# A change to a kernel

A Trainium2 kernel in raw Bass. Each change is traced through the code before it is run; then its result is given, and at the end why.

## The inputs

From the reference program:

~~~python
kernel_name = 'mk_xattn_ffn_d2_seqx_r8_188b6d'
~~~

The reference program's inputs, by name, type and shape:

~~~text
x: float32 [4, 256, 256]
itok_BxS_13_99985: int32 [4, 256]
ctx_2048: float32 [4, 256, 256]
L0_ffn_Wq: float32 [256, 256]
L0_ffn_Wk: float32 [256, 256]
L0_ffn_Wv: float32 [256, 256]
L0_ffn_Wo: float32 [256, 256]
L0_ffn_w_ln1: float32 [256]
L0_ffn_w_ln2: float32 [256]
L0_ffn_Wr: float32 [8, 256]
L0_ffn_Wg: float32 [8, 512, 256]
L0_ffn_Wu: float32 [8, 512, 256]
L0_ffn_Wd: float32 [8, 256, 512]
L1_xattn_w: float32 [256]
L1_xattn_u: float32 [256]
L1_ffn_w1: float32 [1024, 256]
L1_ffn_w2: float32 [256, 1024]
~~~

## The kernel

This version passes the check below. Parts that the changes do not touch are left out, as marked.

~~~python
# ... lines 1 to 7 stand in the diff
    I32 = mybir.dt.int32
    U32 = mybir.dt.uint32
    ALU = mybir.AluOpType
    ACT = mybir.ActivationFunctionType
    AX = mybir.AxisListType.X
    P = 128
    D = 256
    KC = D // P
    N = x.shape[0]
    NT = N // P
    B = 4
    S = N // B
    TB = S // P
    NE_A = ctx_t.shape[1]
    H = 16
    HD = D // H
    NE = wexp.shape[0]
    INTER = 512
    IC = INTER // P
    WE = wexp.shape[2]
    NSLOT = (2 * N + NE * (P - 1)) // P
    NSE = NSLOT + NSLOT % 2
    F1 = w1_t.shape[2]
# ... lines 31 to 35 left out
    with ctx:
        base = ctx.enter_context(ExitStack())
        def sb(scope, name, shape, dt=F):
            return scope.enter_context(nc.sbuf_tensor(name, shape, dt))
        def sem(name):
            return ctx.enter_context(nc.semaphore(name))
# ... lines 42 to 44 left out
        h_t = sb(base, "h_t", [P, KC, N])
        wqkv = sb(base, "wqkv", [P, KC, 3 * D])
        wo = sb(base, "wo", [P, KC, D])
        wr = sb(base, "wr", [P, KC, NE])
        w1q = sb(base, "w1q", [P, KC, F1], BF)
        w2q = sb(base, "w2q", [P, FC, D], BF)
        ident = sb(base, "ident", [P, P])
        ident_b = sb(base, "ident_b", [P, P], BF)
        earlier = sb(base, "earlier", [P, P], BF)
# ... lines 54 to 57 left out
        iota_p = sb(base, "iota_p", [P, P])
        iota_e = sb(base, "iota_e", [P, NT, NE])
        thresh = sb(base, "thresh", [P, NE, NT])
# ... lines 61 to 66 stand in the diff
        w_row = sb(base, "w_row", [KC, P])
        t_row = sb(base, "t_row", [KC, KC, S])
        w_neg = sb(base, "w_neg", [P, KC])
# ... lines 70 to 77 left out
        rs = sb(base, "rs", [P, 5, NT])
        rs_tmp = sb(base, "rs_tmp", [P, 5, NT, 3])
        rs_b = sb(base, "rs_b", [P, NT, 2])
        logit = sb(base, "logit", [P, NT, NE])
        top8 = sb(base, "top8", [P, NT, 8])
        top8i = sb(base, "top8i", [P, NT, 8], U32)
        gate = sb(base, "gate", [P, 4, NT])
# ... lines 85 to 115 left out
        hc = sb(base, "hc", [P, 2, D])
# ... lines 117 to 144 left out
        q_pack1 = sb(scope_b, "q_pack1", [P, H // 2, S], R)
        k_pack1 = sb(scope_b, "k_pack1", [P, H // 2, S], R)
        E_sb = sb(scope_b, "E_sb", [P, E_RING, 3 * P])
        v_aug = sb(scope_b, "v_aug", [P, 2, TB, H, 2 * HD])
        junk = sb(scope_b, "junk", [P, 4, 3 * P], BF)
        negmax = sb(scope_b, "negmax", [P, 2, TB, H])
        negmax_t = sb(scope_b, "negmax_t", [H, S], R)
# ... lines 152 to 154 left out
        q_pack0 = sb(scope_b, "q_pack0", [P, H // 2, S], R)
        k_pack0 = sb(scope_b, "k_pack0", [P, H // 2, S], R)
        q_pack = (q_pack0, q_pack2, q_pack1, q_pack0)
        k_pack = (k_pack0, k_pack2, k_pack1, k_pack0)
        scope_e = ExitStack()
        o_t = sb(scope_e, "o_t", [P, H // 4, S])
# ... lines 161 to 167 stand in the diff
        slot_oh = sb(scope_m, "slot_oh", [P, 2, NT, P], R)
        slot_eq = sb(scope_m, "slot_eq", [P, 2, NT, NSE])
        slot_val = sb(scope_m, "slot_val", [P, 2, NT, NSE], R)
# ... lines 171 to 186 left out
        p_st = sb(scope_c, "p_st", [P, B, KC, S + 1])
        q_st = sb(scope_c, "q_st", [P, B, KC, S + 1])
        e_now = sb(scope_c, "e_now", [P, 2, KC, S])
        e_v = sb(scope_c, "e_v", [P, 2, KC, S])
# ... lines 191 to 202 left out
        bank = [ctx.enter_context(nc.psum_tensor(f"bank{i}", [P, 512], F)) for i in range(8)]
        qk_dram = nc.dram_tensor("qk_dram", (B, 2, 2, P, KC * S), F, kind="Internal").ap()
# ... lines 205 to 207 left out
        in_small = sem("in_small")
# ... lines 209 to 215 left out
        dve_chain = sem("dve_chain")
        act_chain = sem("act_chain")
        stats_in = [sem(f"stats_in{i}") for i in range(5)]
        rstd_in = [sem(f"rstd_in{i}") for i in range(5)]
        ctx_hi_in = sem("ctx_hi_in")
        ctx_lo_in = sem("ctx_lo_in")
        w_abs_in = sem("w_abs_in")
        w_tot = sem("w_tot")
# ... lines 224 to 229 stand in the diff
        a_lo_in = sem("a_lo_in")
        a_up = sem("a_up")
        a_u_in = sem("a_u_in")
# ... lines 233 to 236 left out
        a_lo2_in = sem("a_lo2_in")
# ... lines 238 to 249 left out
        parts_out = [sem(f"parts_out{b}") for b in range(B)]
        pack_in = [sem(f"pack_in{b}") for b in range(B)]
# ... lines 252 to 257 left out
        nm_row = sem("nm_row")
        nm_in = [sem(f"nm_in{b}") for b in range(B)]
# ... lines 260 to 263 left out
        ep_ot = sem("ep_ot")
        ep_h = sem("ep_h")
        ep_ht = sem("ep_ht")
# ... lines 267 to 274 stand in the diff
        xn_out = [sem(f"xn_out{i}") for i in range(2)]
        gate_d = sem("gate_d")
        gate_e = sem("gate_e")
# ... lines 278 to 325 left out
        NP = B * H // 2
        HP = H // 2
        LEAD = 12
        NM_AT = {(b + 1) * HP - LEAD + 1: b for b in range(1, B)}
        P_AT = {1: 6, 3: 7}
# ... lines 331 to 337 stand in the diff
            return bank[0:2] if r < LEAD and r % 2 == 0 else bank[2:4]
        def row_bank_free(r):
            return 2 * (r - 1) if r < LEAD else 2 * r
        def where(n):
            return n // H, n % H
        def ep_batch(m, at):
            b, hp = m // HP, m % HP
            return b - 1 if b >= 1 and hp == at else None
        def quad_at(m):
            g = m // 2 - 1
            return g if m % 2 == 0 and 0 <= g < NP // 2 else None
        KEY_BANK = [4, 5, 7, 3]
# ... lines 350 to 355 stand in the diff
        def _(sp):
            xv = x.rearrange("(i p) d -> p i d", p=P)
            sp.dma_start(x_sb[:, 0:2, :], xv[:, 0:2, :]).then_inc(in_x[0], 16)
# ... lines 359 to 365 stand in the diff
            sp.dma_start(wr[:, :, :], wr_t.rearrange("(k p) n -> p k n", p=P)).then_inc(in_attn_w, 16)
            sp.dma_start(w1_raw.rearrange("p (k n) -> p k n", k=KC), w1_t.rearrange("k p n -> p k n")).then_inc(in_ffn_w, 16)
            sp.dma_start(w2_raw.rearrange("p (k n) -> p k n", k=FC), w2_t.rearrange("k p n -> p k n")).then_inc(in_ffn_w, 16)
            def load_expert(e):
                r = e % RING
                sp.dma_start(we_lo[:, r * WE:(r + 1) * WE].bitcast(F), wexp[e]).then_inc(in_expert[r], 16)
            for e in range(RING - 1):
                load_expert(e)
            def load_pack(b):
# ... lines 375 to 379 left out
                for qk, pack, order in ((0, q_pack, (0, 1, 0)), (1, k_pack, (0, 0, 1))):
                    for odd in range(2):
                        for c, part in enumerate(order):
                            r0 = 64 * odd + HD * c
                            src = qk_dram[b, qk, part].rearrange("(o d c) (k n) -> o d (c k) n", o=2, d=HD, k=KC)[odd]
                            sp.dma_start(pack[b][r0:r0 + HD, :, :].bitcast(F), src).then_inc(pack_in[b], 16)
# ... lines 386 to 390 left out
            def store_max(b):
                sp.wait_ge(nm_row, b + 1)
# ... lines 393 to 395 left out
            def store_x2(i):
                sp.wait_ge(ep_xn, i + 1)
                sp.dma_start(xn_dram[i * P:(i + 1) * P, :], x2_n[:, i % 2, :]).then_inc(xn_out[i % 2], 16)
# ... lines 399 to 429 left out
        def _(pool):
            g = nc.gpsimd
            chain = [0]
            def link(ins):
                chain[0] += 1
                ins.then_inc(pool_chain, 1)
                pool.wait_ge(pool_chain, chain[0])
            def rsqrt(kind, i):
                pool.wait_ge(stats_in[kind], i + 1)
# ... lines 439 to 442 left out
            g.affine_select(out=ident[:, :], in_=ident[:, :], compare_op=ALU.not_equal, fill=1.0,
# ... lines 444 to 466 left out
            link(g.iota(t_row[:, :, :], pattern=[[0, KC], [1, S]], base=0, channel_multiplier=0,
                        allow_small_or_imprecise_dtypes=True))
            g.affine_select(out=t_row[:, :, :], in_=t_row[:, :, :], compare_op=ALU.not_equal, fill=0.0,
                            base=-1, pattern=[[1, KC], [0, S]], channel_multiplier=1)
# ... lines 471 to 477 left out
            link(g.affine_select(out=causal[:, P:2 * P], in_=causal[:, P:2 * P], compare_op=ALU.is_ge,
                                 fill=-BIG, base=0, pattern=[[-1, P]], channel_multiplier=1))
            pool.sem_inc(consts, 1)
# ... lines 481 to 490 stand in the diff
                g.tensor_tensor(x_sb[:, i, :], x_sb[:, i, :], a_y[:, i % 2, 1, :], ALU.add).then_inc(a_x, 1)
                pool.wait_ge(stats_in[1], i + 1)
                g.tensor_scalar(rs_tmp[:, 1, i, 0:1], mv[:, 1, i, 1:2], EPS, 1.0, ALU.add, ALU.mult)
                link(g.tensor_scalar(rs_tmp[:, 1, i, 1:2], mv[:, 1, i, 1:2], 1.0 + EPS, EPS * EPS, ALU.mult, ALU.add))
                g.tensor_tensor(rs_b[:, i, :], rs_tmp[:, 1, i, 0:2], neghalf[:, :], ALU.pow).then_inc(rstd_in[1], 1)
            pool.wait_ge(a_down, 2 * NT)
            pool.wait_ge(stats_in[1], NT)
# ... lines 498 to 500 left out
            def split_expert(e):
# ... lines 502 to 505 left out
                link(g.tensor_scalar(hi, lo.bitcast(F), 1.0, 0.0, ALU.mult, ALU.add))
                g.tensor_tensor(lo, lo.bitcast(F), hi.bitcast(F), ALU.subtract).then_inc(split_done, 1)
            for m in range(NP + HP):
                bt = ep_batch(m, EP_WO)
                if bt is not None:
                    tiles = slice(bt * TB, (bt + 1) * TB)
                    pool.wait_ge(stats_in[2], TB * (bt + 1))
                    link(g.tensor_scalar(rs_tmp[:, 2, tiles, 1], rs_tmp[:, 2, tiles, 1], EPS, 1.0, ALU.add, ALU.mult))
                    g.tensor_tensor(rs[:, 2, tiles], rs_tmp[:, 2, tiles, 1], neghalf[:, :], ALU.pow).then_inc(rstd_in[2], 1)
# ... lines 515 to 525 left out
            pool.wait_ge(stats_in[2], NT)
            for i in range(NT):
                g.tensor_tensor(x_sb[:, i, :], x_sb[:, i, :], res[:, i, :], ALU.add).then_inc(x12_in, 1)
# ... lines 529 to 531 left out
            def gather(i):
                if i >= YB:
                    pool.wait_ge(stats_in[3], i - YB + 1)
# ... lines 535 to 538 left out
            def c_times_v(b):
# ... lines 540 to 542 left out
                if b >= 2:
                    pool.wait_ge(c_ytr, TB * (b - 1))
                g.tensor_tensor(e_v[:, b % 2, :, :], e, values_of(b), ALU.mult).then_inc(c_ev, 1)
            def d_round_h(i):
                pool.wait_ge(d_inv_h, i + 1)
                h = q_h[:, i % H_BUF, :]
                g.tensor_scalar(h, h, q_inv[:, i, 0:1], MAGIC, ALU.mult, ALU.add).then_inc(d_hr, 1)
            def d_round_g(i):
                pool.wait_ge(d_inv_g, i + 1)
                g.tensor_scalar(q_g[:, i % 3, :], q_g[:, i % 3, :], q_inv[:, i, 1:2], MAGIC,
                                ALU.mult, ALU.add).then_inc(d_gr, 1)
# ... lines 554 to 577 left out
        def _(act):
            a = nc.scalar
            act.wait_ge(in_ctx, 16)
            for k in range(KC):
                a.activation(ctx_hi[:, k, :], ctx_sb[:, k, :], ACT.Copy).then_inc(ctx_hi_in, 1)
            def a_first(i):
# ... lines 584 to 586 left out
                a.activation(a_hi[:, i % 2, :, :].rearrange("p k n -> p (k n)"), bank[4][:, 0:D],
                             ACT.Copy).then_inc(a_hi_in, 1)
            def a_share(i):
# ... lines 590 to 592 left out
                a.activation(a_u[:, i % 2, :], bank[0][:, 0:D], ACT.Copy, scale=emask[:, 0, i:i + 1]).then_inc(a_u0, 1)
# ... lines 594 to 601 left out
            def b_turned(i):
                act.wait_ge(b_tr, i + 1)
                a.activation(h_t[:, :, i * P:(i + 1) * P], bank[6][:, 0:D].rearrange("p (k n) -> p k n", k=KC),
                             ACT.Copy).then_inc(b_ht, 1)
            def b_high(m):
# ... lines 607 to 610 left out
                a.activation(qk_parts[:, qk, 0, :, :], bank[7][:, :].rearrange("p (k n) -> p k n", k=KC),
                             ACT.Copy, scale=(HD ** -0.5 if qk == 0 else 1.0)).then_inc(b_hi, 1)
# ... lines 613 to 616 left out
            for i in range(NT):
# ... lines 618 to 624 left out
                a.activation(a_acthi[:, i % 2, :, :].rearrange("p k n -> p (k n)"), bank[5][:, 0:D],
                             ACT.Copy).then_inc(a_hi2_in, 1)
# ... lines 627 to 635 left out
            def v_copy(b):
# ... lines 637 to 641 left out
                a.activation(v_aug[:, b % 2, :, :, 0:HD],
                             bank[EP_X][:, :].rearrange("p (t h d) -> p t h d", t=TB, h=H), ACT.Copy).then_inc(b_vaug, 1)
            def nm_copy(b):
                act.wait_ge(nm_tr, b + 1)
# ... lines 646 to 651 stand in the diff
            for m in range(NP + HP):
                b, hp = m // HP, m % HP
                if m < NP:
# ... lines 655 to 662 left out
                    b_high(P_AT[m])
                bt = ep_batch(m, EP_HT)
                if bt is not None:
# ... lines 666 to 676 stand in the diff
                    v_copy(b + 1)
                gidx = quad_at(m)
                if gidx is not None:
# ... lines 680 to 682 left out
                    a.activation(o_t[:, gidx % 4, :], bank[6][:, 0:S], ACT.Copy).then_inc(o_copied, 1)
            act.wait_ge(gate_d, 1)
            a.activation(gate[:, 1, :], gate[:, 0, :], ACT.Exp).then_inc(gate_e, 1)
            def m_xhigh(s):
# ... lines 687 to 689 left out
                a.activation(xg_hi[:, s % 2, :, :].rearrange("p k n -> p (k n)"), bank[0][:, 0:D],
                             ACT.Copy).then_inc(m_xhi, 1)
# ... lines 692 to 694 left out
            def m_ahigh(s):
                act.wait_ge(m_at, s + 1)
                a.activation(act_hi[:, s % 2, :, :].rearrange("p k n -> p (k n)"), bank[5][:, :],
                             ACT.Copy).then_inc(m_ahi, 1)
            def m_result(s):
# ... lines 700 to 702 left out
                a.activation(y_sb[:, s % 2, :], bank[6 + s % 2][:, 0:D], ACT.Copy).then_inc(m_yc, 1)
# ... lines 704 to 717 left out
            a.activation(p_st[:, :, :, 0:1], ctx_sb[:, :, :].rearrange("p k (b t) -> p b k t", b=B)[:, :, :, 0:1],
                         ACT.Copy, scale=Q_FIRST).then_inc(c_first, 1)
            a.activation(q_st[:, :, :, 0:1], ctx_sb[:, :, :].rearrange("p k (b t) -> p b k t", b=B)[:, :, :, 0:1],
                         ACT.Copy, scale=0.0, bias=Q_FIRST).then_inc(c_first, 1)
            def c_exp(b):
                act.wait_ge(c_tr, TB * (b + 1))
                if b >= 2:
                    act.wait_ge(c_ytr, TB * (b - 1))
# ... lines 726 to 731 left out
            def c_divide(i):
                act.wait_ge(c_ytr, i + 1)
                if i >= 2:
                    act.wait_ge(stats_in[4], i - 1)
# ... lines 736 to 749 left out
            def d_h_copy(i):
# ... lines 751 to 753 left out
                a.activation(q_ht[:, i % 2, :, :].rearrange("p k n -> p (k n)"), bank[6][:, 0:D],
                             ACT.Copy, bias=-MAGIC).then_inc(d_htc, 1)
# ... lines 756 to 763 left out
            def d_g_copy(i):
# ... lines 765 to 767 left out
                for c in range(2):
                    last = a.activation(q_gt[:, i % 2, 4 * c:4 * c + 4, :].rearrange("p k n -> p (k n)"),
                                        bank[4 + c][:, :], ACT.Copy, bias=-MAGIC)
# ... lines 771 to 780 left out
        def _(dve):
            v = nc.vector
            chain = [0]
            def link(ins):
                chain[0] += 1
                ins.then_inc(dve_chain, 1)
                dve.wait_ge(dve_chain, chain[0])
            def stats(kind, i, src):
                link(v.bn_stats(stat6[:, i % 2, :], src))
                v.bn_aggr(mv[:, kind, i, :], stat6[:, i % 2, :]).then_inc(stats_in[kind], 1)
            def normalise(dst, kind, i, src, factor=None):
                return v.tensor_scalar(dst, src, mv[:, kind, i, 0:1],
                                       rs[:, kind, i:i + 1] if factor is None else factor,
                                       ALU.subtract, ALU.mult)
# ... lines 795 to 803 left out
                a_norm(i)
            dve.wait_ge(in_ctx, 16)
            for k in range(KC):
# ... lines 807 to 813 stand in the diff
            link(last)
            v.tensor_scalar(emask[:, 0, :], ge[:, 0, :], -1.0, 1.0, ALU.mult, ALU.add)
            v.tensor_tensor(emask[:, 1, :], ge[:, 0, :], ge[:, 1, :], ALU.subtract)
            v.tensor_tensor(emask[:, 2, :], ge[:, 1, :], ge[:, 2, :], ALU.subtract)
            v.tensor_copy(emask[:, 3, :], ge[:, 2, :]).then_inc(emask_in, 1)
            v.tensor_scalar(w_neg[:, :], decay_sb[:, :], 0.0, None, ALU.min)
            v.scalar_tensor_tensor(e_bias[:, :], decay_sb[:, :], 0.0, bonus_sb[:, :], ALU.max, ALU.add)
            v.tensor_scalar(w_row[:, :], w_row[:, :], -1.0, 0.0, ALU.mult, ALU.min).then_inc(wkv_row, 1)
            dve.wait_ge(emask_in, 1)
            dve.wait_ge(in_x[1], 16)
            def a_low(i):
                dve.wait_ge(a_hi_in, i + 1)
                v.tensor_tensor(a_lo[:, i % 2, :, :].rearrange("p k n -> p (k n)"), bank[4][:, 0:D],
                                a_hi[:, i % 2, :, :].rearrange("p k n -> p (k n)").bitcast(F), ALU.subtract)\
                    .then_inc(a_lo_in, 1)
            def a_select(i):
# ... lines 830 to 832 left out
                for e in range(1, NE_A):
                    last = v.scalar_tensor_tensor(u, bank[e // 2][:, (e % 2) * D:(e % 2 + 1) * D],
                                                  emask[:, e, i:i + 1], u, ALU.mult, ALU.add)
# ... lines 836 to 838 left out
            def a_gate(i):
# ... lines 840 to 842 left out
                v.tensor_tensor(a_act[:, i % 2, :], a_sig[:, i % 2, :], a_u[:, i % 2, :], ALU.mult)\
                    .then_inc(a_act_in, 1)
            def a_low2(i):
                dve.wait_ge(a_hi2_in, i + 1)
                v.tensor_tensor(a_actlo[:, i % 2, :, :].rearrange("p k n -> p (k n)"), bank[5][:, 0:D],
                                a_acthi[:, i % 2, :, :].rearrange("p k n -> p (k n)").bitcast(F), ALU.subtract)\
                    .then_inc(a_lo2_in, 1)
# ... lines 850 to 860 left out
            def b_norm(i):
# ... lines 862 to 865 left out
                normalise(xn_b[:, i % 2, :], 1, i, x_sb[:, i, :], rs_b[:, i, 1:2]).then_inc(b_xn, 1)
            def b_low(m):
                qk = m % 2
                dve.wait_ge(b_hi, m + 1)
                v.scalar_tensor_tensor(qk_parts[:, qk, 1, :, :], bank[7][:, :].rearrange("p (k n) -> p k n", k=KC),
                                       HD ** -0.5 if qk == 0 else 1.0, qk_parts[:, qk, 0, :, :].bitcast(F),
                                       ALU.mult, ALU.subtract).then_inc(b_lo, 1)
            def quantise(step):
                j = step // 3
                raw, dst = ((w1_raw, w1q), (w2_raw, w2q))[j]
# ... lines 876 to 902 left out
            for i in range(NT):
# ... lines 904 to 919 left out
                if i == 1:
                    dve.wait_ge(in_ffn_w, 32)
                    v.tensor_reduce(wabs[:, 0:1], w1_raw, AX, ALU.add, apply_absolute_value=True)
                    v.tensor_reduce(wabs[:, 1:2], w2_raw, AX, ALU.add, apply_absolute_value=True).then_inc(w_abs_in, 1)
                if i == 2:
                    dve.wait_ge(w_tot, 1)
                    link(v.tensor_scalar(wmean[:, :], bank[7][:, 0:2], 1.0 / (F1 * D), EPS, ALU.mult, ALU.max))
                    v.reciprocal(wscale[:, :], wmean[:, :]).then_inc(w_scale_in, 1)
# ... lines 928 to 945 left out
                row_pair(r)
            b_norm(6)
            row_pair(8)
# ... lines 949 to 954 stand in the diff
                    o = src[:, :].rearrange("p (h c) -> p h c", h=H)
                    last = v.reciprocal(rden[:, t, :], o[:, :, HD])
                link(last)
                for t, src in enumerate((bank[EP_X], bank[EP_Y])):
                    o = src[:, :].rearrange("p (h c) -> p h c", h=H)
# ... lines 960 to 966 stand in the diff
                for i in tiles:
                    last = v.bn_stats(stat6[:, i % 2, :], res[:, i, :])
                link(last)
                for i in tiles:
                    last = v.bn_aggr(mv[:, 2, i, :], stat6[:, i % 2, :])
                link(last)
                for i in tiles:
                    v.scalar_tensor_tensor(rs_tmp[:, 2, i, 1:2], mv[:, 2, i, 0:1], mv[:, 2, i, 0:1], mv[:, 2, i, 1:2],
                                           ALU.mult, ALU.add).then_inc(stats_in[2], 1)
            def ep_rms(bt):
                dve.wait_ge(rstd_in[2], bt + 1)
                for i in range(bt * TB, (bt + 1) * TB):
                    if bt >= 1:
                        dve.wait_ge(xn_out[i % 2], 16 * bt)
                    v.scalar_tensor_tensor(x2_n[:, i % 2, :], res[:, i, :], rs[:, 2, i:i + 1], ln2_row[:, :],
                                           ALU.mult, ALU.mult).then_inc(ep_xn, 1)
# ... lines 983 to 990 stand in the diff
                for i in tiles:
                    last = v.max_index(top8i[:, i, :], top8[:, i, :], logit[:, i, :])
                last.then_inc(ep_lgc, 1)
            def split_piece(e, j):
                if j == 0:
                    dve.wait_ge(in_expert[e], 16)
                piece = slice(e * WE + j * WE // W_PIECES, e * WE + (j + 1) * WE // W_PIECES)
                link(v.tensor_copy(we_hi[:, piece], we_lo[:, piece].bitcast(F)))
                low = v.tensor_tensor(we_lo[:, piece], we_lo[:, piece].bitcast(F), we_hi[:, piece].bitcast(F),
                                      ALU.subtract)
# ... lines 1001 to 1019 stand in the diff
            for c in range(2):
                last = v.tensor_tensor(onehot[:, c, :, :], iota_e[:, :, :],
# ... lines 1022 to 1031 stand in the diff
                                 ALU.is_lt))
            link(v.tensor_reduce(nslot[:, :], cmp_e[:, :, :], AX, ALU.add))
            link(v.tensor_tensor_scan(incl[:, :], nslot[:, :], zero8[:, :], 0.0, ALU.add, ALU.add))
            link(v.tensor_tensor(rowbase[:, :], incl[:, :], nslot[:, :], ALU.subtract))
            link(v.scalar_tensor_tensor(rank[:, :, :], rowbase[:, :].unsqueeze(1).to_broadcast([P, NT, NE]), float(P),
                                        bank[1][:, 0:NT * NE].rearrange("p (i e) -> p i e", i=NT), ALU.mult, ALU.add))
            for c in range(2):
                last = v.tensor_tensor(rank2[:, c, :, :], onehot[:, c, :, :], rank[:, :, :], ALU.mult)
            link(last)
            link(v.tensor_reduce(pos_f[:, :, :], rank2[:, :, :, :], AX, ALU.add))
            link(v.tensor_copy(pos_i[:, :, :], pos_f[:, :, :]))
# ... lines 1043 to 1049 stand in the diff
                                     pos_sf[:, 0, c, :].unsqueeze(2).to_broadcast([P, NT, NSE]), ALU.is_equal))
                v.tensor_tensor(slot_val[:, c, :, :], slot_eq[:, c, :, :],
                                tok_no[:, :].unsqueeze(2).to_broadcast([P, NT, NSE]), ALU.mult).then_inc(route_oh, 1)
            dve.wait_ge(route_mm, 1)
            v.tensor_copy(slot_tok[:, :], bank[2][:, 0:NSE]).then_inc(route_tok, 1)
            link(v.tensor_tensor(cmp_s[:, :, :], iota_s[:, :, :], incl[:, :].unsqueeze(1).to_broadcast([P, NSE, NE]),
                                 ALU.is_ge))
            link(v.tensor_reduce(slot_ef[:, :], cmp_s[:, :, :], AX, ALU.add))
            v.tensor_copy(incl_i[:, :], incl[:, :])
            v.tensor_scalar(slot_e[:, :], slot_ef[:, :], float(NE - 1), 1.0, ALU.min, ALU.add)
            link(v.tensor_scalar(ring_f[:, :], slot_ef[:, :], float(NE - 1), None, ALU.min))
            for e in range(RING, NE, RING):
# ... lines 1062 to 1067 stand in the diff
                                xg_hi[:, s % 2, :, :].rearrange("p k n -> p (k n)").bitcast(F), ALU.subtract)\
                    .then_inc(m_xlo, 1)
            def m_alow(s):
                dve.wait_ge(m_ahi, s + 1)
                v.tensor_tensor(act_lo[:, s % 2, :, :].rearrange("p k n -> p (k n)"), bank[5][:, :],
                                act_hi[:, s % 2, :, :].rearrange("p k n -> p (k n)").bitcast(F), ALU.subtract)\
                    .then_inc(m_alo, 1)
            def m_gate(s):
                dve.wait_ge(m_sil, s + 1)
                dve.wait_ge(m_u, s + 1)
                v.tensor_tensor(act_m[:, s % 2, :], sil[:, s % 2, :], bank[3 + s % 2][:, :], ALU.mult).then_inc(m_act, 1)
# ... lines 1079 to 1087 left out
            def c_combine(i):
# ... lines 1089 to 1091 left out
                for c in range(2):
                    link(v.scalar_tensor_tensor(x_sb[:, i, :], yc[:, i % YB, c, :], gate[:, 2 + c, i:i + 1],
                                                x_sb[:, i, :], ALU.mult, ALU.add))
                link(v.bn_stats(stat6[:, i % 2, :], x_sb[:, i, :]))
                v.bn_aggr(mv[:, 3, i, :], stat6[:, i % 2, :]).then_inc(stats_in[3], 1)
            def c_norm(i):
# ... lines 1098 to 1100 left out
                normalise(hc[:, i % 2, :], 3, i, x_sb[:, i, :]).then_inc(c_h, 1)
# ... lines 1102 to 1115 left out
            def c_result(i):
# ... lines 1117 to 1123 left out
                v.bn_aggr(mv[:, 4, i, :], stat6[:, i % 2, :]).then_inc(stats_in[4], 1)
            def d_h_scales(i):
# ... lines 1126 to 1132 left out
                v.reciprocal(q_inv[:, i, 0:1], q_unit[:, i, 0:1]).then_inc(d_inv_h, 1)
                v.tensor_tensor(q_deq[:, i, 0:1], q_unit[:, i, 0:1], wmean[:, 0:1], ALU.mult).then_inc(d_deq_h, 1)
            def d_g_scales(i):
# ... lines 1136 to 1139 left out
                v.reciprocal(q_inv[:, i, 1:2], q_unit[:, i, 1:2]).then_inc(d_inv_g, 1)
            def d_last(i):
# ... lines 1142 to 1144 left out
                v.scalar_tensor_tensor(x_out[:, i % 2, :], bank[7 - i % 2 * 7][:, 0:D],
                                       q_deq[:, i, 1:2], x_sb[:, i, :], ALU.mult, ALU.add).then_inc(d_out, 1)
# ... lines 1147 to 1176 left out
        def _(pe):
            t_ = nc.tensor
# ... lines 1179 to 1182 left out
            def transpose_d(dst, src, chunks=KC, idt=None):
                for k in range(chunks):
                    last = t_.transpose(dst[:, k * P:(k + 1) * P], src[:, k * P:(k + 1) * P],
                                        ident[:, :] if idt is None else idt)
                return last
# ... lines 1188 to 1193 left out
            def a_first(i):
# ... lines 1195 to 1197 left out
                if i >= 1:
                    pe.wait_ge(a_lo_in, i)
                transpose_d(bank[4], a_h[:, i % 2, :]).then_inc(a_tr, 1)
            def a_upper(i, c):
                pe.wait_ge(a_lo_in, i + 1)
# ... lines 1203 to 1207 left out
            def a_middle(i):
                pe.wait_ge(a_act_in, i + 1)
                if i >= 1:
                    pe.wait_ge(a_lo2_in, i)
                transpose_d(bank[5], a_act[:, i % 2, :]).then_inc(a_tr2, 1)
            def a_lower(i, c):
                pe.wait_ge(a_lo2_in, i + 1)
# ... lines 1215 to 1222 left out
            def b_product(n):
# ... lines 1224 to 1229 left out
                pe.wait_ge(b_ht, TB * (b + 1))
# ... lines 1231 to 1240 left out
            for i in range(NT):
# ... lines 1242 to 1252 left out
                if i == 2:
                    pe.wait_ge(w_abs_in, 1)
                    pe.wait_ge(consts, 2)
                    t_.matmul(bank[7][:, 0:2], ones_f[:, :], wabs[:, :], start=True, stop=True).then_inc(w_tot, 1)
# ... lines 1257 to 1259 left out
            def v_proj(b):
                for t in range(TB):
                    for k in range(KC):
                        last = t_.matmul(bank[EP_X][:, t * D:(t + 1) * D], h_t[:, k, b * S + t * P:b * S + (t + 1) * P],
                                         wqkv[:, k, 2 * D:3 * D], start=(k == 0), stop=(k == KC - 1))
                last.then_inc(b_v, 1)
            def max_rows(b):
# ... lines 1267 to 1269 left out
                elif b == 1:
                    pe.wait_ge(b_lo, 2 * B)
                else:
                    pe.wait_ge(ep_htc, b - 1)
                for t in range(TB):
                    last = t_.transpose(bank[EP_Z][0:H, t * P:(t + 1) * P], negmax[:, b % 2, t, :], ident[:, :])
                last.then_inc(nm_tr, 1)
            def heads_of(r):
                b, j = r // HP, r % HP
                return b, j, [slice(64 * odd, 64 * odd + 3 * HD) for odd in range(2)]
            def score_row_pair(r):
# ... lines 1281 to 1288 left out
                for t in range(TB):
                    for odd in range(2):
                        last = t_.matmul(row_banks(r)[odd][:, t * P:t * P + (t + 1) * P],
                                         q[parts[odd], j, t * P:(t + 1) * P], k[parts[odd], j, 0:(t + 1) * P],
                                         start=True, stop=True)
                        if t == TB - 1:
                            last.then_inc(s_done, 1)
            def score_col_pair(r):
                b, j, _ = heads_of(r)
                if j == 0:
# ... lines 1299 to 1304 stand in the diff
                    t_.matmul(bank[4 + odd][:, 0:3 * P], ident_b[:, :], causal_t[:, :], start=True, stop=False)
                for odd in range(2):
                    t_.matmul(bank[4 + odd][:, 0:S], k[parts[odd], j, 0:P], q[parts[odd], j, :], start=False, stop=False)
                for odd in range(2):
                    t_.matmul(bank[4 + odd][:, S:S + P], k[parts[odd], j, P:S], q[parts[odd], j, P:S],
                              start=False, stop=True).then_inc(st_done, 1)
            def weighted_values(g):
# ... lines 1312 to 1317 left out
                dst = bank[6]
                for half in range(TB):
                    for n in range(4 * g, 4 * g + 4):
                        h = n % H
                        r = slice(32 * (n % 4), 32 * (n % 4) + 32)
                        E = E_sb[:, n % E_RING, :]
                        if half == 0:
                            t_.matmul(dst[r, 0:S], v_aug[:, b % 2, 0, h, :], E[:, 0:S], start=True, stop=False)
                        else:
                            t_.matmul(dst[r, P:S], v_aug[:, b % 2, 1, h, :], E[:, S:S + P], start=False, stop=True)\
                                .then_inc(av_done, 1)
            def ep_turn_o(bt):
# ... lines 1330 to 1336 stand in the diff
                                            ident[:, :])
# ... lines 1338 to 1373 stand in the diff
            score_row_pair(10)
            b_turn(7)
            score_row_pair(11)
            for m in range(NP + HP):
                b, hp = m // HP, m % HP
                if m < NP:
                    score_col_pair(m)
                if m in NM_AT:
# ... lines 1382 to 1392 stand in the diff
                if hp == V_AT and b + 1 < B:
                    pe.wait_ge(b_vaug, b + 1)
                    if b >= 1:
                        pe.wait_ge(stats_in[2], TB * b)
# ... lines 1397 to 1400 left out
                if gidx is not None:
# ... lines 1402 to 1404 left out
            t_.matmul(bank[1][:, 0:(NT + 1) * NE], earlier[:, :], flat, start=True, stop=False)
            for i in range(NT):
                reps = NT - i
                last = t_.matmul(bank[1][:, (i + 1) * NE:(NT + 1) * NE].rearrange("p (i e) -> p i e", i=reps),
# ... lines 1409 to 1414 stand in the diff
                    pe.wait_ge(route_oh, c + 1)
                last = t_.matmul(bank[2][:, 0:NSE], slot_oh[:, c, i, :], slot_val[:, c, i, :],
                                 start=(n == 0), stop=(n == 2 * NT - 1))
# ... lines 1418 to 1477 left out
            def c_keys(i):
                b, tt = i // TB, i % TB
                dst = keys_of(b)
# ... lines 1481 to 1487 left out
            def c_result(i):
# ... lines 1489 to 1492 left out
                if i >= 2:
                    pe.wait_ge(stats_in[4], i - 1)
                cols = slice(tt * P, (tt + 1) * P)
                for j, (st, now) in enumerate(((q_st, e_now), (p_st, e_v))):
                    for k in range(KC):
                        dst = bank[i % 2][:, (1 - j) * D + k * P:(1 - j) * D + (k + 1) * P]
# ... lines 1499 to 1522 left out
            def d_down_products(i):
# ... lines 1524 to 1526 left out
                elif i == 1:
                    pe.wait_ge(stats_in[4], NT - 1)
# ... lines 1529 to 1541 left out
            pe.wait_ge(c_pq, B)
# ... lines 1543 to 1555 left out
def kernel(**inputs):
# ... lines 1557 to 1559 left out
    def arr(name):
        return np.asarray(inputs[name])
    P, D = 128, 256
    x = arr("x")
    wg, wu, wd = arr("L0_ffn_Wg"), arr("L0_ffn_Wu"), arr("L0_ffn_Wd")
    NE, INTER = wg.shape[0], wg.shape[1]
# ... lines 1566 to 1573 left out
    col = lambda a: a.reshape(D // P, P).T
    w1, w2 = arr("L1_ffn_w1"), arr("L1_ffn_w2")
    laid = {
        "x": x.reshape(-1, D),
        "ids": arr("itok_BxS_13_99985").reshape(-1, P).T,
        "ctx_t": arr("ctx_2048").transpose(2, 0, 1),
        "wqkv_t": np.concatenate([arr("L0_ffn_Wq").T[:, spread], arr("L0_ffn_Wk").T[:, spread], arr("L0_ffn_Wv").T], axis=1),
        "wo_t": arr("L0_ffn_Wo").T,
        "wr_t": arr("L0_ffn_Wr").T,
# ... lines 1583 to 1588 stand in the diff
        "w1_t": w1.T.reshape(D // P, P, w1.shape[0]),
        "w2_t": w2.T.reshape(w2.shape[1] // P, P, D),
    }
# ... lines 1592 to 1598 left out
    mixed_block_kernel(nc, *args, out)
    r = run_bass_kernel_spmd(nc, [arrays], core_ids=[0])
    return r.results[0]["out"].reshape(x.shape)
~~~

## The check

Each version is built for the chip and then run in the instruction-level simulator with its race detector on. The run must end, and the outputs must be finite and agree with the reference within bounds. A version can fail by a data race, a semaphore race, a deadlock, NaN or inf, wrong values, a read of memory that it has not written, or a refusal by the build. The simulator fills memory that was never written with NaN and refuses most reads of bytes that still belong to an earlier tile. The race detector takes semaphore waits and drains, with what follows from them, as order. Queue order serves between TensorE's matmuls and transposes, except in the row-tile case below; on another engine it does not order a compute instruction's write after an earlier compute instruction's read, whatever the distance. It also counts as data races, when nothing orders them, two engines on one PSUM bank and 32-partition quadrant, reads included; two matmuls from different row tiles of one tiling mode into one bank and quadrant; and two Pool instructions in which different Q7 cores both read or both write the same 16 partitions, the cores being counted from each operand's start partition. A wait on an engine's compute instruction covers its earlier compute instructions. Most reads of SBUF or PSUM bytes last written under another tensor's name are refused, padding included.

## Change 1, to the kernel above

~~~diff
--- before.py
+++ after.py
@@ -1,7 +1,7 @@
 import concourse.bass as bass
 from concourse import mybir
 from contextlib import ExitStack
-def mixed_block_kernel(nc, x, ids, ctx_t, wqkv_t, wo_t, wr_t, wexp, ln1, ln2, decay, decay_row, bonus, w1_t, w2_t, out):
+def mixed_block_kernel(nc, x, ids, ctx_t, wqkv_t, wo_t, wr_t, wexp, ln1, ln2, ln2_col, decay, decay_row, bonus, w1_t, w2_t, out):
     F = mybir.dt.float32
     R = mybir.dt.float32r
     BF = mybir.dt.bfloat16
@@ -61,6 +61,9 @@
         iota_s = sb(base, "iota_s", [P, NSE, NE])
         tok_no = sb(base, "tok_no", [P, NT])
         ln1_sb = sb(base, "ln1_sb", [P, KC])
+        ln2_sb = sb(base, "ln2_sb", [P, KC])
+        wc = sb(base, "wc", [P, KC, NE])
+        ratio = sb(base, "ratio", [P, 2, NT])
         ln2_row = sb(base, "ln2_row", [P, D])
         decay_sb = sb(base, "decay_sb", [P, KC])
         bonus_sb = sb(base, "bonus_sb", [P, KC])
@@ -161,7 +164,6 @@
         h_tok = sb(scope_e, "h_tok", [P, 2, D])
         ho_t = sb(scope_e, "ho_t", [P, 2, KC, P])
         x2_n = sb(scope_e, "x2_n", [P, 2, D])
-        x2_t = sb(scope_e, "x2_t", [P, 2, KC, P])
         scope_e.close()
         scope_b.close()
         scope_m = ExitStack()
@@ -224,6 +226,13 @@
         w_scale_in = sem("w_scale_in")
         w_quant = sem("w_quant")
         wqkv_scaled = sem("wqkv_scaled")
+        wr_scaled = sem("wr_scaled")
+        wo_tr = sem("wo_tr")
+        ep_bs = sem("ep_bs")
+        ep_bsc = sem("ep_bsc")
+        wo_turned_in = sem("wo_turned_in")
+        wc_mm = sem("wc_mm")
+        wc_in = sem("wc_in")
         a_h_in = sem("a_h_in")
         a_tr = sem("a_tr")
         a_hi_in = sem("a_hi_in")
@@ -267,8 +276,6 @@
         ep_htc = sem("ep_htc")
         ep_wo = sem("ep_wo")
         ep_xn = sem("ep_xn")
-        ep_xt = sem("ep_xt")
-        ep_xtc = sem("ep_xtc")
         ep_lg = sem("ep_lg")
         ep_lgc = sem("ep_lgc")
         x12_in = sem("x12_in")
@@ -331,7 +338,7 @@
         QUANT_AT = 2
         W_PIECES = 4
         SPLIT_AT = [2 * HP + 2, 2 * HP + 6, 3 * HP + 2]
-        EP_OT, EP_HT, EP_WO, EP_RMS, EP_XT, EP_LG = 1, 2, 3, 4, 6, 7
+        EP_BASE, EP_OT, EP_HT, EP_WO, EP_RMS = 0, 1, 2, 3, 4
         V_AT = 4
         EP_X, EP_Y, EP_Z = 0, 1, 7
         def row_banks(r):
@@ -350,6 +357,8 @@
         EXP_BANK = [6, 2, 6, 2]
         def values_of(b):
             return ctx_sb[:, :, b * S:(b + 1) * S]
+        def wo_turned(m, k):
+            return hc[:, m, k * P:(k + 1) * P]
         def keys_of(b):
             return bank[KEY_BANK[b]][:, :].rearrange("p (k t) -> p k t", k=KC)
         @block.sync
@@ -359,7 +368,7 @@
             sp.dma_start(ctx_sb[:, :, :], ctx_t.rearrange("(k p) e f -> p k (e f)", p=P)).then_inc(in_ctx, 16)
             sp.dma_start(ids_sb[:, :], ids).then_inc(in_small, 16)
             sp.dma_start(x_sb[:, 2:NT, :], xv[:, 2:NT, :]).then_inc(in_x[1], 16)
-            for dst, src in ((ln1_sb, ln1), (ln2_row, ln2.to_broadcast([P, D])), (decay_sb, decay), (w_row, decay_row), (bonus_sb, bonus)):
+            for dst, src in ((ln1_sb, ln1), (ln2_row, ln2.to_broadcast([P, D])), (ln2_sb, ln2_col), (decay_sb, decay), (w_row, decay_row), (bonus_sb, bonus)):
                 sp.dma_start(dst[:, :], src).then_inc(in_small, 16)
             sp.dma_start(wqkv[:, :, :], wqkv_t.rearrange("(k p) n -> p k n", p=P)).then_inc(in_attn_w, 16)
             sp.dma_start(wo[:, :, :], wo_t.rearrange("(k p) n -> p k n", p=P)).then_inc(in_attn_w, 16)
@@ -481,10 +490,13 @@
             for b in range(2):
                 g.memset(k_pack[b][:, :, :].bitcast(F), 1.0).then_inc(pack_ones, 1)
             pool.wait_ge(in_attn_w, 48)
-            pool.wait_ge(in_small, 96)
+            pool.wait_ge(in_small, 112)
             for k in range(KC):
                 last = g.tensor_scalar(wqkv[:, k, :], wqkv[:, k, :], ln1_sb[:, k:k + 1], 1.0, ALU.mult, ALU.mult)
             last.then_inc(wqkv_scaled, 1)
+            for k in range(KC):
+                last = g.tensor_scalar(wr[:, k, :], wr[:, k, :], ln2_sb[:, k:k + 1], 1.0, ALU.mult, ALU.mult)
+            last.then_inc(wr_scaled, 1)
             for i in range(NT):
                 pool.wait_ge(a_y_in, i + 1)
                 link(g.tensor_tensor(x_sb[:, i, :], x_sb[:, i, :], a_y[:, i % 2, 0, :], ALU.add))
@@ -646,6 +658,10 @@
                 if b >= 1:
                     act.wait_ge(nm_in[b - 1], 32)
                 a.activation(negmax_t[:, :], bank[EP_Z][0:H, 0:S], ACT.Copy, scale=-1.0).then_inc(nm_row, 1)
+            act.wait_ge(wo_tr, 1)
+            a.activation(hc[:, :, :].rearrange("p m n -> p (m n)"), bank[4][:, :], ACT.Copy).then_inc(wo_turned_in, 1)
+            act.wait_ge(wc_mm, 1)
+            a.activation(wc[:, :, :].rearrange("p k e -> p (k e)"), bank[5][:, 0:KC * NE], ACT.Copy).then_inc(wc_in, 1)
             nm_copy(0)
             b_turned(6)
             b_turned(7)
@@ -666,11 +682,6 @@
                     act.wait_ge(ep_ht, bt + 1)
                     a.activation(ho_t[:, :, :, :].rearrange("p t k n -> p (t k n)"), bank[EP_Z][:, :], ACT.Copy)\
                         .then_inc(ep_htc, 1)
-                bt = ep_batch(m, EP_XT)
-                if bt is not None:
-                    act.wait_ge(ep_xt, bt + 1)
-                    a.activation(x2_t[:, :, :, :].rearrange("p t k n -> p (t k n)"), bank[EP_Y][:, :], ACT.Copy)\
-                        .then_inc(ep_xtc, 1)
                 if m == 0:
                     v_copy(0)
                 if hp == V_AT and b + 1 < B:
@@ -807,7 +818,7 @@
                 dve.wait_ge(ctx_hi_in, k + 1)
                 v.tensor_tensor(ctx_lo[:, k, :], ctx_sb[:, k, :], ctx_hi[:, k, :].bitcast(F), ALU.subtract)\
                     .then_inc(ctx_lo_in, 1)
-            dve.wait_ge(in_small, 96)
+            dve.wait_ge(in_small, 112)
             link(v.tensor_copy(ids_f[:, :], ids_sb[:, :]))
             for j in range(3):
                 last = v.tensor_scalar(ge[:, j, :], ids_f[:, :], float(3125 * (j + 1)), None, ALU.is_ge)
@@ -949,6 +960,11 @@
             b_norm(7)
             for r in range(9, LEAD):
                 row_pair(r)
+            def ep_scale(bt):
+                dve.wait_ge(ep_bs, bt + 1)
+                tiles = slice(bt * TB, (bt + 1) * TB)
+                v.tensor_tensor(logit[:, tiles, :], bank[EP_Z][:, 0:TB * NE].rearrange("p (t e) -> p t e", t=TB),
+                                ratio[:, 1, tiles].unsqueeze(2).to_broadcast([P, TB, NE]), ALU.mult).then_inc(ep_bsc, 1)
             def ep_norm(bt):
                 dve.wait_ge(ep_ot, bt + 1)
                 for t, src in enumerate((bank[EP_X], bank[EP_Y])):
@@ -960,7 +976,7 @@
                     v.tensor_tensor(h_tok[:, t, :].rearrange("p (h d) -> p h d", h=H), o[:, :, 0:HD],
                                     rden[:, t, :].unsqueeze(2).to_broadcast([P, H, HD]), ALU.mult).then_inc(ep_h, 1)
             def ep_add(bt):
-                dve.wait_ge(ep_wo, bt + 1)
+                dve.wait_ge(ep_wo, TB * (bt + 1))
                 tiles = range(bt * TB, (bt + 1) * TB)
                 both = res[:, bt * TB:(bt + 1) * TB, :].rearrange("p t d -> p (t d)")
                 link(v.tensor_tensor(both, bank[EP_X][:, :], both, ALU.add))
@@ -983,8 +999,8 @@
             def ep_top(bt):
                 dve.wait_ge(ep_lg, bt + 1)
                 tiles = range(bt * TB, (bt + 1) * TB)
-                link(v.tensor_copy(logit[:, bt * TB:(bt + 1) * TB, :].rearrange("p t e -> p (t e)"),
-                                   bank[EP_Z][:, 0:TB * NE]))
+                both = logit[:, bt * TB:(bt + 1) * TB, :].rearrange("p t e -> p (t e)")
+                link(v.tensor_tensor(both, bank[EP_Y][:, 0:TB * NE], both, ALU.add))
                 for i in tiles:
                     last = v.max(top8[:, i, :], logit[:, i, :])
                 link(last)
@@ -1001,19 +1017,22 @@
                 if j == W_PIECES - 1:
                     low.then_inc(split_done, 1)
             for m in range(NP + HP):
-                for at, piece in ((EP_OT, ep_norm), (EP_WO, ep_add), (EP_RMS, ep_rms), (EP_LG, ep_top)):
+                for at, piece in ((EP_BASE, ep_scale), (EP_OT, ep_norm), (EP_WO, ep_top), (EP_WO, ep_add),
+                                  (EP_RMS, ep_rms)):
                     bt = ep_batch(m, at)
-                    if bt is not None:
+                    if bt is not None and (bt < B - 1 or at < EP_WO or piece is ep_top):
                         piece(bt)
                 if m in P_AT:
                     b_low(P_AT[m])
                 if m + LEAD < NP:
                     row_pair(m + LEAD)
+                if m == 0:
+                    link(v.reciprocal(ratio[:, 0, :], rs_b[:, :, 1]))
+                    link(v.tensor_tensor(ratio[:, 1, :], ratio[:, 0, :], rs_b[:, :, 0], ALU.mult))
                 for e, at in enumerate(SPLIT_AT):
                     if 0 <= m - at < W_PIECES:
                         split_piece(e, m - at)
             dve.wait_ge(ep_lgc, B)
-            v.tensor_tensor(gate[:, 0, :], top8[:, :, 1], top8[:, :, 0], ALU.subtract).then_inc(gate_d, 1)
             for c in range(2):
                 last = v.tensor_copy(sel_f[:, c, :], top8i[:, :, c])
             link(last)
@@ -1022,10 +1041,6 @@
                                        sel_f[:, c, :].unsqueeze(2).to_broadcast([P, NT, NE]), ALU.is_equal)
             link(last)
             v.tensor_tensor(picked[:, 0:NT, :], onehot[:, 0, :, :], onehot[:, 1, :, :], ALU.add).then_inc(picked_in, 1)
-            dve.wait_ge(gate_e, 1)
-            link(v.tensor_scalar(gate[:, 0, :], gate[:, 1, :], 1.0, None, ALU.add))
-            link(v.reciprocal(gate[:, 2, :], gate[:, 0, :]))
-            v.tensor_tensor(gate[:, 3, :], gate[:, 1, :], gate[:, 2, :], ALU.mult)
             dve.wait_ge(ranks, 1)
             counts = bank[1][:, NT * NE:(NT + 1) * NE]
             link(v.tensor_tensor(cmp_e[:, :, :], thresh[:, :, :], counts.unsqueeze(2).to_broadcast([P, NE, NT]),
@@ -1043,7 +1058,12 @@
             v.tensor_scalar(pos_si[:, 0, :, :], pos_i[:, :, :], 7, None, ALU.arith_shift_right)
             link(v.tensor_scalar(pos_si[:, 1, :, :], pos_i[:, :, :], P - 1, None, ALU.bitwise_and))
             link(v.tensor_copy(pos_sf[:, :, :, :], pos_si[:, :, :, :]))
+            ep_add(B - 1)
             for c in range(2):
+                if c == 1:
+                    ep_rms(B - 1)
+                    link(v.tensor_tensor(gate[:, 0, :], top8[:, :, 1], top8[:, :, 0], ALU.subtract))
+                    v.tensor_tensor(gate[:, 0, :], gate[:, 0, :], rs[:, 2, :], ALU.mult).then_inc(gate_d, 1)
                 v.tensor_tensor(slot_oh[:, c, :, :], iota_p[:, :].unsqueeze(1).to_broadcast([P, NT, P]),
                                 pos_sf[:, 1, c, :].unsqueeze(2).to_broadcast([P, NT, P]), ALU.is_equal)
                 link(v.tensor_tensor(slot_eq[:, c, :, :], iota_s[:, :, 0].unsqueeze(1).to_broadcast([P, NT, NSE]),
@@ -1062,6 +1082,10 @@
                 link(v.tensor_scalar(wrap_f[:, :], slot_ef[:, :], float(e), float(RING), ALU.is_ge, ALU.mult))
                 link(v.tensor_tensor(ring_f[:, :], ring_f[:, :], wrap_f[:, :], ALU.subtract))
             v.tensor_scalar(slot_r[:, :], ring_f[:, :], float(WE), None, ALU.mult).then_inc(route_pos, 1)
+            dve.wait_ge(gate_e, 1)
+            link(v.tensor_scalar(gate[:, 0, :], gate[:, 1, :], 1.0, None, ALU.add))
+            link(v.reciprocal(gate[:, 2, :], gate[:, 0, :]))
+            v.tensor_tensor(gate[:, 3, :], gate[:, 1, :], gate[:, 2, :], ALU.mult)
             def m_xlow(s):
                 dve.wait_ge(m_xhi, s + 1)
                 v.tensor_tensor(xg_lo[:, s % 2, :, :].rearrange("p k n -> p (k n)"), bank[0][:, 0:D],
@@ -1299,6 +1323,8 @@
                     pe.wait_ge(nm_in[b], 32)
                 if r >= 1:
                     pe.wait_ge(exp_done, 2 * r)
+                else:
+                    pe.wait_ge(wc_in, 1)
                 q, k = q_pack[b], k_pack[b]
                 parts = [slice(64 * odd, 64 * odd + 3 * HD + 1) for odd in range(2)]
                 for odd in range(2):
@@ -1330,7 +1356,7 @@
                 pe.wait_ge(o_copied, 4 * (bt + 1))
                 pe.wait_ge(b_vaug, min(bt + 2, B))
                 if bt >= 1:
-                    pe.wait_ge(ep_xtc, bt)
+                    pe.wait_ge(ep_lgc, bt)
                 for t in range(TB):
                     for gr in range(H // 4):
                         last = t_.transpose(bank[(EP_X, EP_Y)[t]][:, gr * P:(gr + 1) * P], o_t[:, gr, t * P:(t + 1) * P],
@@ -1338,36 +1364,56 @@
                 last.then_inc(ep_ot, 1)
             def ep_turn_h(bt):
                 pe.wait_ge(ep_h, TB * (bt + 1))
-                if bt >= 1:
-                    pe.wait_ge(ep_lgc, bt)
+                pe.wait_ge(ep_bsc, bt + 1)
                 for t in range(TB):
                     last = transpose_d(bank[EP_Z][:, t * D:(t + 1) * D], h_tok[:, t, :])
                 last.then_inc(ep_ht, 1)
-            def ep_out(bt):
+            def ep_base(bt):
+                pe.wait_ge(nm_row, min(bt + 2, B))
+                if bt >= 1:
+                    pe.wait_ge(ep_htc, bt)
+                for t in range(TB):
+                    for k in range(KC):
+                        last = t_.matmul(bank[EP_Z][:, t * NE:(t + 1) * NE],
+                                         h_t[:, k, bt * S + t * P:bt * S + (t + 1) * P], wr[:, k, :],
+                                         start=(k == 0), stop=(k == KC - 1))
+                last.then_inc(ep_bs, 1)
+            def ep_logits(bt):
                 pe.wait_ge(ep_htc, bt + 1)
                 for t in range(TB):
                     for k in range(KC):
-                        last = t_.matmul(bank[EP_X][:, t * D:(t + 1) * D], ho_t[:, t, k, :], wo[:, k, :],
-                                         start=(k == 0), stop=(k == KC - 1))
-                last.then_inc(ep_wo, 1)
-            def ep_turn_x(bt):
-                pe.wait_ge(ep_xn, TB * (bt + 1))
-                for t in range(TB):
-                    last = transpose_d(bank[EP_Y][:, t * D:(t + 1) * D], x2_n[:, t, :])
-                last.then_inc(ep_xt, 1)
-            def ep_logits(bt):
-                pe.wait_ge(ep_xtc, bt + 1)
-                pe.wait_ge(nm_row, min(bt + 3, B))
-                for t in range(TB):
-                    for k in range(KC):
-                        last = t_.matmul(bank[EP_Z][:, t * NE:(t + 1) * NE], x2_t[:, t, k, :], wr[:, k, :],
+                        last = t_.matmul(bank[EP_Y][:, t * NE:(t + 1) * NE], ho_t[:, t, k, :], wc[:, k, :],
                                          start=(k == 0), stop=(k == KC - 1))
                 last.then_inc(ep_lg, 1)
+            def ep_out(bt, t):
+                for k in range(KC):
+                    last = t_.matmul(bank[EP_X][:, t * D:(t + 1) * D], ho_t[:, t, k, :], wo[:, k, :],
+                                     start=(k == 0), stop=(k == KC - 1))
+                last.then_inc(ep_wo, 1)
+            def turn_wo():
+                pe.wait_ge(a_lo_in, NT)
+                for m in range(KC):
+                    for k in range(KC):
+                        last = t_.transpose(bank[4][:, (m * KC + k) * P:(m * KC + k + 1) * P],
+                                            wo[:, k, m * P:(m + 1) * P], ident[:, :])
+                last.then_inc(wo_tr, 1)
+            def join_weights():
+                pe.wait_ge(wr_scaled, 1)
+                pe.wait_ge(wo_turned_in, 1)
+                pe.wait_ge(a_lo2_in, NT)
+                for k in range(KC):
+                    for m in range(KC):
+                        last = t_.matmul(bank[5][:, k * NE:(k + 1) * NE], wo_turned(m, k), wr[:, m, :],
+                                         start=(m == 0), stop=(m == KC - 1))
+                last.then_inc(wc_mm, 1)
             score_row_pair(0)
             score_row_pair(1)
             b_product(5)
+            turn_wo()
             for r in range(2, 9):
                 score_row_pair(r)
+                if r == 4:
+                    join_weights()
             max_rows(0)
             score_row_pair(9)
             b_turn(6)
@@ -1382,11 +1428,15 @@
                     max_rows(NM_AT[m])
                 if m in P_AT:
                     b_product(P_AT[m])
-                for at, piece in ((EP_OT, ep_turn_o), (EP_HT, ep_turn_h), (EP_WO, ep_out), (EP_XT, ep_turn_x),
-                                  (EP_LG, ep_logits)):
+                for at, piece in ((EP_BASE, ep_base), (EP_OT, ep_turn_o), (EP_HT, ep_turn_h), (EP_WO, ep_logits)):
                     bt = ep_batch(m, at)
                     if bt is not None:
                         piece(bt)
+                bt = ep_batch(m, EP_WO)
+                if bt is not None:
+                    ep_out(bt, 0)
+                    if bt < B - 1:
+                        ep_out(bt, 1)
                 if m == 0:
                     pe.wait_ge(max_done, 2 * (LEAD - 1))
                     v_proj(0)
@@ -1409,6 +1459,7 @@
                                  ones_b[:, :], picked[:, i:i + 1, :].to_broadcast([P, reps, NE]),
                                  start=False, stop=(i == NT - 1))
             last.then_inc(ranks, 1)
+            ep_out(B - 1, 1)
             for n in range(2 * NT):
                 c, i = n // NT, n % NT
                 if i == 0:
@@ -1583,6 +1634,7 @@
         "wexp": np.concatenate([up, down], axis=2),
         "ln1": col(arr("L0_ffn_w_ln1")),
         "ln2": arr("L0_ffn_w_ln2").reshape(1, -1),
+        "ln2_col": col(arr("L0_ffn_w_ln2")),
         "decay": col(arr("L1_xattn_w")),
         "decay_row": arr("L1_xattn_w").reshape(D // P, P),
         "bonus": col(arr("L1_xattn_u")),
~~~

### Trace

**Step 1. Hunks in order.**
- Signature and `laid`: new input `ln2_col`.
- New `ln2_sb`, `wc`, `ratio` in base. `x2_t` leaves scope_e.
- Semaphores `wr_scaled`, `wo_tr`, `ep_bs`, `ep_bsc`, `wo_turned_in`, `wc_mm`, `wc_in` added. `ep_xt` and `ep_xtc` removed.
- Offsets: `EP_BASE`=0, `EP_XT` and `EP_LG` gone. `wo_turned` views `hc`.
- SP: one more `in_small` DMA. Pool and DVE wait for 112, and Pool scales `wr`.
- ACT: copies bank 4 to `hc` and bank 5 to `wc`. The `x2_t` copy is removed.
- DVE: `ep_scale` (bank 7 to `logit`); `ep_add` waits `TB*(bt+1)`; `ep_top` adds bank 1 to `logit` and now comes before `ep_add`; batch 3's add and rms are deferred; `ratio`; gate work moved.
- PE: `wc_in` wait; `ep_turn_o` waits `ep_lgc`; `ep_turn_h` waits `ep_bsc`; `ep_base`, `ep_logits`, `ep_out(bt, t)`, `turn_wo`, `join_weights` new or rewritten.

**Step 2. Sizes and input count.** N=1024 fits `NT`=8 with S=256 and TB=2. The `in_small` DMAs are ids plus six in the loop, 7*16=112. Both printed waits say 112. Space shrinks in scope_e by 2 KiB and grows in base by about 140 bytes, so no sum is needed.

**Step 3. Is the algebra right?** `rs_b[..,0]` is (var+EPS)^-0.5. `rs_b[..,1]` is (var(1+EPS)+EPS²)^-0.5, which is layernorm followed by rms. `h_t` carries factor 1, so `h_t@wr` times `ratio[:,1]` = rs_b0/rs_b1 gives the plain layernorm residual times the scaled router. `wc` chunk k is the sum over m of `wo_turned(m,k).T @ wr[m]`. `turn_wo` puts the transpose of `wo[:, k, m*P:]` at column block m*KC+k, which is `hc[:, m, k*P:]`. The indices agree. The missing rms factor is positive per token, so the top two are unchanged, and the gate difference is multiplied by `rs[:, 2, :]`. No wrong value shows here.

**Step 4. Setup banks.** `turn_wo` writes bank 4 after `a_lo_in` >= NT, so DVE's last read is done, and ACT's read as well because `a_low` waits `a_hi_in`. `join_weights` writes bank 5 after `a_lo2_in` >= NT. The next writer is `score_col_pair(0)`, which waits `wc_in` 1. That wait is on ACT's second copy and covers the first. In bank 5, k=0's group closes before k=1's `start` clears bits, so its data stays, as the PSUM page of the Trainium skill describes. `wr` is read after `wr_scaled`. Whether `hc` has an earlier user lies in left-out lines.

**Step 5. Bank 7 (`EP_Z`).** `NM_AT` gives max_rows at m=5, 13, 21. `ep_base(0)` at m=8 waits `nm_row` 2. `ep_base(1)` at m=16 waits `nm_row` 3 and `ep_htc` 1. `ep_base(3)` at m=32 waits 4 and 3. `ep_turn_h(bt)` waits `ep_bsc` bt+1, so `ep_scale`'s read is over. max_rows(2) at m=13 waits `ep_htc` 1, which follows `ep_turn_h(0)` at m=10. This bank is ordered throughout.

**Step 6. `logit` and `ratio` on DVE.** Does `ep_top` read `logit` with nothing after `ep_scale`? It waits `ep_lg`, which PE raises after its own wait on `ep_bsc`, so the order is carried through PE. Both `ratio` instructions are linked at m=0, long before `ep_scale(0)` at m=8.

**Step 7. `ep_wo` counts and progress.** Batches 0 to 2 give two increments each. Batch 3 gives one at m=35 and one after `ranks`, for 8 in all. DVE's `ep_add(3)` waits 8 after its own `ranks` wait, and PE issues `ep_out(3, 1)` with no wait in between. Pool's batch 3 rstd needs `stats_in[2]` 8, which `ep_add(3)` supplies before `ep_rms(3)` waits for it. No cycle shows.

**Step 8. Banks 0 and 1 in `ep_turn_o`.** The removed wait was `pe.wait_ge(ep_xtc, bt)`. It followed `ep_xt`, `ep_xn` and `ep_rms`, hence `ep_add(bt-1)`. The new one is `pe.wait_ge(ep_lgc, bt)`. `ep_lgc` comes from the last `max_index` in `ep_top`. The DVE list now reads `(EP_WO, ep_top), (EP_WO, ep_add)`, so the increment precedes `ep_add`, whose first instruction reads `bank[EP_X][:, :]`. The new wait covers bank 1 and leaves bank 0 open. Does another PE wait cover it?
- bt=1, m=17: at m=12 (b=1, hp=4) PE waited `stats_in[2]` >= 2, which `ep_add(0)` raises last. Ordered.
- bt=2, m=25: at m=20 (b=2) PE waited `stats_in[2]` >= 4. Ordered.
- bt=3, m=33: the matching point is m=28 with b=3, and `hp == V_AT and b + 1 < B` is 4 < 4, false. No `stats_in[2]` wait of 6 happens.

**Step 9. Other routes for bt=3.** `ep_add(2)` runs on DVE at m=27. PE's printed waits from there to m=33:
- `score_col_pair` 27 to 31: `exp_done`, from ACT.
- `ep_base(3)`: `nm_row` 4 (ACT, from m≈21) and `ep_htc` 3. The latter leads back to `ep_h` 6 of DVE's m=26, before `ep_add(2)`.
- `ep_turn_o(3)`: `o_copied` 16 (ACT), `b_vaug` 4 (from m=20), `ep_lgc` 3, which is raised before `ep_add(2)`.
- `ep_bsc` 4 would cover it, but only `ep_turn_h(3)` at m=34 waits for that.

Row pairs stop at m=19 (`m + LEAD < NP`), so `max_done` brings nothing new. ACT's printed waits in this range, `ep_ht` among them, do not lead past DVE's m=26 either. Some waits of `weighted_values` and of ACT's exp are left out. What they feed (E, v_aug, o_t) has no visible link to `ep_add`. So the transposes of `ep_turn_o(3)` into bank 0 have no order against the read by `ep_add(2)`: a write after a read between two engines on one bank, in all quadrants.

**Step 10. The remaining places.** `ep_logits` writes bank 1 after `ep_htc`, which follows both `ep_norm` reads. The `ranks` matmul into bank 1 follows `picked`, built after `ep_top(3)`. `gate[:, 0, :]` is overwritten only after `gate_e`. `ep_rms(3)` now writes `x2_n` after `slot_oh` and `slot_eq` have begun in scope_m. Whether their bytes meet stays open.

**Step 11. Weighing.** The unordered pair on bank 0 exists on every schedule, since the detector judges by waits rather than by distance in time. Values would probably still come out right, because DVE is likely well past `ep_add(2)` when PE reaches m=33. The overlay question of step 10 is only possible. The expected first failure is a data race on bank 0 between `ep_add(2)` and `ep_turn_o(3)`.

Verdict before the run: it fails with a data race (chance of passing: 13 in 100).

### Result

The version failed with a data race.

~~~text
PsumBankConflict: PSUM bank conflict (core 0): PE WRITE(bank0) and the earlier DVE READ(bank0) both use PSUM bank 0, partitions 0-31, and nothing orders them: the earlier instruction is DVE instruction #476 and engine PE is only synchronized with DVE instructions through #475.
Prior Instruction I-2185 : DVE TensorTensor wait:S[ep_wo]>=6 out=[dt.float32@res_set+1024:[[2048, 128], [1, 512]]] in=[dt.float32@bank0_set:[[512, 128], [1, 512]], dt.float32@res_set+1024:[[2048, 128], [1, 512]]] op=AluOpType.add  update:S[dve_chain]++1
Current Instruction I-3946 :  PE Matmult wait:S[ep_lgc]>=3 out=[dt.float32@bank0_set:[[512, 128], [1, 128]]] in=[dt.float32@ident_set:[[128, 128], [1, 128]], dt.float32@o_t_set:[[1024, 128], [1, 128]]] start_tensor_calc=True stop_tensor_calc=True is_transpose=True tile_size=(128, 128) tile_position=(0, 0) 
~~~

## Trying a fix

Steps 8 and 9 found this fault. DVE #476, waiting `ep_wo` 6, is `ep_add(2)` reading bank 0; the PE write waiting `ep_lgc` 3 is `ep_turn_o(3)`. A repair needs a count raised after that read: `stats_in[2]` 6, which also follows `ep_top(2)`.

~~~diff
--- before.py
+++ after.py
@@ -1357,5 +1357,5 @@
                 pe.wait_ge(b_vaug, min(bt + 2, B))
                 if bt >= 1:
-                    pe.wait_ge(ep_lgc, bt)
+                    pe.wait_ge(stats_in[2], TB * bt)
                 for t in range(TB):
                     for gr in range(H // 4):
~~~

`ep_add(bt - 1)` ends by raising `stats_in[2]` to `TB * bt`, after its linked read of bank 0 and after `ep_top(bt - 1)` read bank 1. One wait therefore frees both banks. For bt=3 the count 6 needs only `ep_wo` 6, which PE raised at m=27, so no cycle arises. Space is unchanged. The main risk is a hidden later fault, in the deferred `ep_rms(3)` beside scope_m or in left-out users of `hc`. Chance of passing: 80 in 100.

The patched version passed the check.

The patched version passed, which confirms that `stats_in[2]` closes the race; it was not run on a chip. The patch cures the fault. PE now also waits for the batch's statistics, which come after the bank read. In the forecast, "needs only `ep_wo` 6" is too strong: DVE must first pass `ep_top(2)`, which waits `ep_lg` 3; PE raises that at m=27 too.

## Why change 1 failed

The check's text decides this: two engines on one PSUM bank and quadrant need an order, reads included. Before the change, the `ep_xtc` wait reached past the add through `ep_xt`, `ep_xn` and `ep_rms`. The Trainium skill's PSUM page says the hardware neither arbitrates nor stalls; accesses that met would raise `PSUM_COLLISION`, and the read could return wrong data.

The trace in hindsight. The verdict before the run was right. Step 8 decided it: `ep_lgc` is raised before `ep_add`, and the covering `stats_in[2]` wait is missing at m=28.

One detail of step 9 is false: "`ep_h` 6 of DVE's m=26". With `EP_OT` = 1, `ep_norm(2)` runs at m = 24 + 1 = 25. Both m=25 and m=26 precede m=27, so the finding holds.

Step 9 also rested on left-out waits in `weighted_values` and ACT's exp; the message settles that none of them orders this pair. Step 4's earlier user of `hc` and step 10's `x2_n` overlay were left open. The patched version keeps both, and the check accepts them; this says nothing about the chip.

To carry over. When a wait is replaced by one on another semaphore, check for each bank or buffer that the old wait guarded that the new increment comes after the other engine's last access, or that another wait gives that order. Trace the last batch separately, since a guard such as `b + 1 < B` may drop the wait that covers the others.
